# A change to a kernel

A Trainium2 kernel in raw Bass. Each change is traced through the code before it is run; then its result is given, and at the end why.

## The inputs

From the reference program:

~~~python
kernel_name = 'mk_adj_resnorm_d2_adj_r2_2e3fe5'
~~~

The reference program's inputs, by name, type and shape:

~~~text
x: float32 [5120, 64]
adj: float32 [5120, 5120]
L0_gnn_W_u: float32 [64, 64]
L0_gnn_diag_u: float32 [2048]
L0_gnn_par_u: float32 [2]
L0_gnn_W_i: float32 [64, 64]
L0_gnn_diag_i: float32 [3072]
L0_gnn_par_i: float32 [2]
L0_gnn_ln_gamma: float32 [64]
L0_gnn_ln_beta: float32 [64]
L1_gnn_weights: float32 [4, 64, 64]
L1_gnn_bias: float32 [64]
~~~

## The kernel

This version passes the check below. Parts that the changes do not touch are left out, as marked.

~~~python
import numpy as np
import concourse.bass as bass
import concourse.mybir as mybir
from concourse.alu_op_type import AluOpType as ALU
F32 = mybir.dt.float32
ACT = mybir.ActivationFunctionType
N, D = 5120, 64
USERS = 2048
P = 128
BLK = 512
# ... lines 11 to 17 stand in the diff
LO, HI = slice(0, D), slice(D, 2 * D)
def unit_of(s, i):
    return NB * s + (i if s % 2 == 0 else NB - 1 - i)
def row_of(u):
    return u // NB, (u % NB if (u // NB) % 2 == 0 else NB - 1 - u % NB)
UNITS = 4 * NB
def row_blocks(s, i):
    if s == 0 and i < PLAIN:
        return ([("single", j, LO, -1) for j in range(i, PLAIN)]
                + [("pair", j, None, unit_of(0, j)) for j in range(i)])
    if s == 0:
        return ([("pair", j, None, unit_of(0, j)) for j in range(PLAIN)]
                + [("single", j, HI, unit_of(0, j)) for j in range(PLAIN, i)])
    if s == 1:
        return ([("single", i, HI, unit_of(0, i))]
                + [("pair", j, None, unit_of(1, j)) for j in range(NB - 1, i, -1)])
# ... lines 34 to 40 stand in the diff
    return j == NB - 1
def dve_sums(u):
    return row_of(u) != (3, 0)
def act_sums(u):
    s, i = row_of(u)
    return {0: i >= PLAIN, 1: i < PLAIN + 1, 2: True, 3: True}[s]
def act_saves(u):
    return row_of(u)[0] < 3 and has("pair", u)
def dve_saves(u):
    s, i = row_of(u)
    return s == 0 and i > PLAIN
# ... lines 52 to 63 stand in the diff
    def link(self, ins):
# ... lines 65 to 76 stand in the diff
    with ctx:
        def sb(name, shape):
            return ctx.enter_context(nc.sbuf_tensor(name, shape, F32))
        def sem(name):
            return ctx.enter_context(nc.semaphore(name))
        ring = sb("ring", [P, RING, SUB, BLK])
        kept = sb("kept", [P, NB, SUB, BLK])
        ops = sb("ops", [P, TILES, 2 * D])
        acc = sb("acc", [P, TILES, D])
        save = sb("save", [P, NB, BLK])
# ... lines 87 to 107 stand in the diff
        plain_used = sem("plain_used")
        fused_done = sem("fused_done")
        turned_a, turned_d = sem("turned_a"), sem("turned_d")
        kept_a, kept_d = sem("kept_a"), sem("kept_d")
        col_out = sem("col_out")
        col_turned = sem("col_turned")
        col_ready = sem("col_ready")
        h_done = sem("h_done")
        h_saved = sem("h_saved")
        blocks_used = sem("blocks_used")
        row_done = sem("row_done")
        sum_a, sum_d = sem("sum_a"), sem("sum_d")
        saved_a, saved_d = sem("saved_a"), sem("saved_d")
        row_turned = sem("row_turned")
        row_ready = sem("row_ready")
        pair_turned = sem("pair_turned")
        feat_ready = sem("feat_ready")
        proj_done = sem("proj_done")
        proj_used = sem("proj_used")
        var_ready, rstd_ready = sem("var_ready"), sem("rstd_ready")
        dve_step = sem("dve_step")
# ... lines 129 to 183 stand in the diff
                for a in range(SUB):
                    ins = nc.tensor.matmul(bank[into][LO if a % 2 == 0 else HI, :], lhs(a), rhs(a),
                                           start=first and a < 2, stop=last and a >= 2)
                return ins
            def transposes(into, src):
# ... lines 189 to 266 stand in the diff
                    pe.wait_ge(row_ready, u + 1)
# ... lines 268 to 279 stand in the diff
                if w:
                    pe.wait_ge(feat_ready, w)
                else:
                    pe.wait_ge(kept_a, EACH * ALL_H)
# ... lines 284 to 311 stand in the diff
                        pe.wait_ge(sum_d, upto(dve_sums, v))
                        pe.wait_ge(saved_a, upto(act_saves, v))
# ... lines 314 to 399 stand in the diff
                    act.wait_ge(pair_turned, w + 1)
                    if w:
                        act.wait_ge(proj_done, w)
# ... lines 403 to 425 stand in the diff
                    elif s == 2:
                        ins = copy(into[HI], single_bank[HI, :])
                    elif i:
                        ins = copy(into[LO], single_bank[LO, :])
                    else:
                        ins = copy(into, single_bank[:, :])
                    ins.then_inc(sum_a, 1)
                if act_saves(u):
                    act.wait_ge(sum_d, upto(dve_sums, u))
                    if upto(act_sums, u):
                        act.wait_ge(sum_a, upto(act_sums, u))
                    if dve_saves(u):
                        ins = copy(save[:, i, :], single_bank[:, :])
                    elif s == 1:
                        ins = copy(save[LO, i, :], pair_bank[LO, :])
# ... lines 441 to 448 stand in the diff
        @block.vector
        def _(dve):
            steps = Steps(dve, dve_step)
# ... lines 452 to 523 stand in the diff
                norms += 1
                for a in range(SUB):
                    ins = nc.vector.bn_stats(stats[:, a, :], src[:, a, :])
                link(ins)
                for a in range(SUB):
                    ins = nc.vector.bn_aggr(mv[:, a, :], stats[:, a, :])
                link(ins)
                nc.vector.tensor_scalar(veps[:, :], mv[:, :, 1], EPS, None, ALU.add).then_inc(var_ready, 1)
                dve.wait_ge(rstd_ready, norms)
                for a in range(SUB):
                    ins = nc.vector.tensor_scalar(to[:, a, :], src[:, a, :], mv[:, a, 0:1], rstd[:, a:a + 1],
                                                  ALU.subtract, ALU.mult)
                return ins
# ... lines 537 to 571 stand in the diff
                        found = (s == 1 and i > 0) or (s == 2 and i < NB - 1) or s == 3
                        first = single_bank[part, :]
                        if found:
                            dve.wait_ge(saved_a, upto(act_saves, unit_of(s - 1, i)))
                            if s == 1 and i > PLAIN:
                                dve.wait_ge(saved_d, upto(dve_saves, unit_of(s - 1, i)))
                    if found:
                        ins = add(into[part], first, save[part, i, :])
                    else:
                        ins = nc.vector.tensor_copy(into[part], first)
                    if has("pair", u) and not (s == 0 and i >= PLAIN):
                        link(ins)
                        ins = add(into[end], pair_bank[end, :], into[end])
                    ins.then_inc(sum_d, 1)
                if dve_saves(u):
# ... lines 587 to 611 stand in the diff
        def _(pool):
            nc.gpsimd.memset(minus_half[:, :], -0.5).then_inc(const_step, 1)
            nc.gpsimd.memset(ident[:, :], 0.0).then_inc(const_step, 1)
# ... lines 615 to 620 stand in the diff
def kernel(x, adj, L0_gnn_W_u, L0_gnn_diag_u, L0_gnn_par_u, L0_gnn_W_i, L0_gnn_diag_i, L0_gnn_par_i,
           L0_gnn_ln_gamma, L0_gnn_ln_beta, L1_gnn_weights, L1_gnn_bias):
    import concourse.bacc as bacc
    from concourse.bass_utils import run_bass_kernel_spmd
    nc = bacc.Bacc("TRN2", target_bir_lowering=False, num_devices=1, dynamic_dma_scratch_size=1024)
    lay = np.ascontiguousarray
    x, adj = np.asarray(x), np.asarray(adj)
    def blocks(m):
        return lay(m.reshape(NB, SUB, P, NB, BLK).transpose(3, 0, 2, 1, 4)).reshape(NB * NB, P, SUB * BLK)
    def by_partition(v):
# ... lines 631 to 637 stand in the diff
        "gamma": lay(L0_gnn_ln_gamma), "beta": lay(L0_gnn_ln_beta),
        "bias": lay(L1_gnn_bias), "weights": lay(L1_gnn_weights),
    }
    t = {name: nc.dram_tensor(name, a.shape, F32, kind="ExternalInput").ap() for name, a in arrays.items()}
    out = nc.dram_tensor("out", (P, TILES, D), F32, kind="ExternalOutput").ap()
# ... lines 643 to 646 left out
~~~

## The check

Each version is built for the chip and then run in the instruction-level simulator with its race detector on. The run must end, and the outputs must be finite and agree with the reference within bounds. A version can fail by a data race, a semaphore race, a deadlock, NaN or inf, wrong values, a read of memory that it has not written, or a refusal by the build. The simulator fills memory that was never written with NaN and refuses most reads of bytes that still belong to an earlier tile.

## Change 1, to the kernel above

~~~diff
--- before.py
+++ after.py
@@ -11,7 +11,7 @@
 SUB = BLK // P
 NB = N // BLK
 TILES = N // P
-FUSED = 4
+FUSED = 3
 PLAIN = NB - FUSED
 RING = NB
 EPS = 1e-5
@@ -34,7 +34,18 @@
     if s == 2:
         return ([("single", i, LO, unit_of(1, i))]
                 + [("pair", j, None, unit_of(2, j)) for j in range(i)])
-    return [("single", j, HI, unit_of(2, j)) for j in range(NB - 1, i - 1, -1)]
+    js = list(range(NB - 1, i - 1, -1))
+    if i == NB - 2:
+        js.reverse()
+    return [("single", j, HI, unit_of(2, j)) for j in js]
+AHEAD = {NB: (NB + 1, NB + 2), 2 * NB: (2 * NB + 1, 2 * NB + 2), 3 * NB: (3 * NB + 1,)}
+EARLY = {u for rows in AHEAD.values() for u in rows}
+def sweep_order():
+    for u in range(UNITS):
+        for v in AHEAD.get(u, ()):
+            yield v, 0
+        for m in range(u in EARLY, len(row_blocks(*row_of(u)))):
+            yield u, m
 def has(kind, u):
     return any(b[0] == kind for b in row_blocks(*row_of(u)))
 def stays(j):
@@ -52,12 +63,19 @@
 def upto(flag, u):
     return sum(flag(v) for v in range(u + 1))
 def projection(u):
-    s, i = row_of(u)
-    return {1: 0, 3: NB}[s] + u % NB
-TURN = 2 * NB
+    return u - NB
+def projections_in(u):
+    if u == 2 * NB:
+        return [u - 2, u - 1]
+    return [u - 2] if NB <= u - 2 < 2 * NB - 2 else []
+LANES = 3
+LAST = PLAIN - 1
+assert PLAIN == 2 * FUSED + 1
 COLS = NB
 ALL_H = FUSED * NB
+ALL_PLAIN = 2 * NB * FUSED
 EACH = SUB // 2
+ZEROED = 2
 class Steps:
     def __init__(self, eng, sem):
         self.eng, self.sem, self.base, self.n = eng, sem, 0, 0
@@ -65,12 +83,6 @@
         self.n += 1
         ins.then_inc(self.sem, 1)
         self.eng.wait_ge(self.sem, self.base + self.n)
-def projections_in(u):
-    if u == 2 * NB:
-        return [u - 2, u - 1]
-    if u == UNITS:
-        return [u - 2, u - 1]
-    return [u - 2] if NB <= u - 2 < 2 * NB - 2 or 3 * NB <= u - 2 else []
 def build(nc, a_nat, a_tr, x, xT, w_u, w_i, diag, par_u, par_i, gamma, beta, bias, weights, out):
     from contextlib import ExitStack
     ctx = ExitStack()
@@ -87,21 +99,32 @@
         sums = sb("sums", [P, 2, BLK])
         tmp = sb("tmp", [P, SUB, D])
         work = sb("work", [P, SUB, D])
-        result = sb("result", [P, SUB, D])
         pfused = sb("pfused", [P, SUB, D])
+        result = pfused
         feat = sb("feat", [P, BLK])
         ident = sb("ident", [P, P])
-        w10_sb, w32_sb = sb("w10_sb", [P, D]), sb("w32_sb", [P, D])
-        wu_sb, wi_sb = sb("wu_sb", [D, D]), sb("wi_sb", [D, D])
+        w_pair = sb("w_pair", [P, 2 * D])
+        w_z = sb("w_z", [P, 2 * D])
+        w_w = sb("w_w", [P, 2 * D])
+        w_ui = sb("w_ui", [P, 2 * D])
         gamma_sb, beta_sb, bias_sb = sb("gamma_sb", [P, D]), sb("beta_sb", [P, D]), sb("bias_sb", [P, D])
         diag_sb, par_sb, coef = sb("diag_sb", [P, TILES]), sb("par_sb", [P, 4]), sb("coef", [P, 2])
         stats, mv = sb("stats", [P, SUB, 6]), sb("mv", [P, SUB, 2])
         veps, rstd, minus_half = sb("veps", [P, SUB]), sb("rstd", [P, SUB]), sb("minus_half", [P, SUB])
-        xT_sb = save[0:D].rearrange("p b c -> p (b c)")
+        xT_sb = save[:, 0:NB // 2, :].rearrange("p b c -> p (b c)")
+        w10_in, w32_in = tmp[:, 0, :], tmp[:, 1, :]
         bank = [ctx.enter_context(nc.psum_tensor(f"bank{n}", [P, BLK], F32)) for n in range(8)]
         PAIR_BANK, TURN_BANK, PROJ_BANK = 4, 6, 7
+        COL_BANK = 3
+        def single_bank_of(u):
+            return (u + 1) % 4
+        def column_sum(lane):
+            return feat[:, :] if lane == 2 else sums[:, lane, :]
         loaded = [sem(f"loaded{n}") for n in range(RING)]
+        xT_in, x_in = sem("xT_in"), sem("x_in")
+        w_in = sem("w_in")
         inputs_in = sem("inputs_in")
+        weights_ready = sem("weights_ready")
         const_step = sem("const_step")
         xw_done = sem("xw_done")
         e_ready = sem("e_ready")
@@ -129,55 +152,61 @@
         result_ready = sem("result_ready")
         stored = sem("stored")
         block = ctx.enter_context(nc.Block())
-        INPUTS = 15
+        INPUTS = 13
         NORMS = 3 * NB
-        def slot_of(b, fused):
-            return (2 * b + (not fused)) % RING
+        GROUPS = TILES // SUB // 2
+        def slot_of(b, lane):
+            return (LANES * b + lane) % RING
+        def loads_of(q, b, lane):
+            return LANES * NB // RING * q + (LANES * b + lane) // RING + 1
+        def plain_count(q, b, lane):
+            return 2 * NB * q + 2 * b + lane
         @block.sync
         def _(sp):
             def load(slot, src):
                 sp.dma_start(ring[:, slot], src).then_inc(loaded[slot], 16)
-            def wait_used(q, b, fused):
-                if fused:
+            def wait_used(q, m):
+                b, lane = m // LANES, m % LANES
+                if lane:
+                    sp.wait_ge(plain_used, plain_count(q, b, lane))
+                else:
                     sp.wait_ge(turned_d, EACH * (NB * q + b + 1))
-                else:
-                    sp.wait_ge(plain_used, NB * q + b + 1)
-            back = RING // 2
             def turn(q, first):
-                for b in range(NB):
-                    for fused in (True, False):
-                        if b >= back:
-                            wait_used(q, b - back, fused)
-                        elif not first:
-                            wait_used(q - 1, b + NB - back, fused)
-                        col = q + PLAIN if fused else q
-                        load(slot_of(b, fused), a_nat[bass.ds(col * NB + b, 1)].rearrange("o p c -> p (o c)")
-                             .rearrange("p (a c) -> p a c", a=SUB))
+                for m in range(LANES * NB):
+                    b, lane = m // LANES, m % LANES
+                    if m >= RING:
+                        wait_used(q, m - RING)
+                    elif not first:
+                        wait_used(q - 1, m + LANES * NB - RING)
+                    col = 2 * q + lane - 1 if lane else q + PLAIN
+                    load(slot_of(b, lane), a_nat[bass.ds(col * NB + b, 1)].rearrange("o p c -> p (o c)")
+                         .rearrange("p (a c) -> p a c", a=SUB))
+            sp.dma_start(xT_sb, xT).then_inc(xT_in, 16)
+            sp.dma_start(acc[:, :, :], x).then_inc(x_in, 16)
             turn(0, True)
             with sp.Fori(1, FUSED) as q:
                 turn(q, False)
-            for c in range(FUSED, PLAIN):
-                for b in range(NB):
-                    if c == FUSED:
-                        wait_used(FUSED - 1, NB - back + b // 2, b % 2 == 0)
-                    else:
-                        wait_used(c - 1, b, False)
-                    load(b, a_nat[c * NB + b].rearrange("p (a c) -> p a c", a=SUB))
+            for b in range(NB):
+                wait_used(FUSED - 1, LANES * NB - RING + b)
+                load(b, a_nat[LAST * NB + b].rearrange("p (a c) -> p a c", a=SUB))
             gone = []
-            for u in range(UNITS):
-                s, i = row_of(u)
-                row = row_blocks(s, i)
-                for m, (kind, j, half, need) in enumerate(row):
-                    if stays(j):
-                        continue
-                    n = len(gone)
-                    if n < RING:
-                        wait_used(PLAIN - 1, n, False)
-                    else:
-                        sp.wait_ge(*gone[n - RING])
-                    load(n % RING, a_tr[i * NB + j].rearrange("p (a c) -> p a c", a=SUB))
-                    done = sum(g[0] is blocks_used for g in gone)
-                    gone.append((row_done, u + 1) if m == len(row) - 1 else (blocks_used, done + 1))
+            counted = 0
+            for u, m in sweep_order():
+                i, row = row_of(u)[1], row_blocks(*row_of(u))
+                j = row[m][1]
+                if stays(j):
+                    continue
+                n = len(gone)
+                if n < RING:
+                    sp.wait_ge(plain_used, ALL_PLAIN + n + 1)
+                else:
+                    sp.wait_ge(*gone[n - RING])
+                load(n % RING, a_tr[i * NB + j].rearrange("p (a c) -> p a c", a=SUB))
+                if m == len(row) - 1:
+                    gone.append((row_done, u + 1))
+                else:
+                    counted += 1
+                    gone.append((blocks_used, counted))
         @block.tensor
         def _(pe):
             def single(into, lhs, rhs, first=True, last=True):
@@ -189,78 +218,72 @@
                 for a in range(SUB):
                     ins = nc.tensor.transpose(bank[into][:, a * P:(a + 1) * P], src(a), ident[:, :])
                 return ins
-            pe.wait_ge(inputs_in, 16 * INPUTS)
-            for g in range(TILES // 8):
-                w = wu_sb if g * 8 * P < USERS else wi_sb
-                for t in range(8):
-                    tile = g * 8 + t
-                    ins = nc.tensor.matmul(bank[g][:, t * D:(t + 1) * D],
-                                           xT_sb[:, tile * P:(tile + 1) * P], w[:, :], start=True, stop=True)
+            pe.wait_ge(xT_in, 16)
+            pe.wait_ge(w_in, 16 * 4)
+            for g in range(GROUPS):
+                if g >= 4:
+                    pe.wait_ge(e_ready, 2 * (g - 3))
+                for a in range(SUB):
+                    t = SUB * g + a
+                    for n, half in enumerate((LO, HI)):
+                        ins = nc.tensor.matmul(bank[2 * (g % 4) + n][:, a * P:(a + 1) * P],
+                                               xT_sb[half, t * P:(t + 1) * P], w_ui[half, :],
+                                               start=True, stop=True)
                 ins.then_inc(xw_done, 1)
-            pe.wait_ge(e_ready, TILES // 8)
+            pe.wait_ge(e_ready, 2 * GROUPS)
             pe.wait_ge(const_step, 3)
             def column_block(b, slot, at, into):
                 pe.wait_ge(loaded[slot], at)
                 return single(into, lambda a: ops[:, SUB * b + a, HI], lambda a: ring[:, slot, a, :],
                               b == 0, b == NB - 1)
-            def turn_column(k, which):
+            def turn_column(k, lane, first):
                 pe.wait_ge(col_out, k + 1)
-                transposes(2 + which, lambda a: sums[:, which, a * P:(a + 1) * P]).then_inc(col_turned, 1)
-            def add_h(q, b, first):
+                if not first:
+                    pe.wait_ge(col_ready, k)
+                transposes(COL_BANK, lambda a: column_sum(lane)[:, a * P:(a + 1) * P]).then_inc(col_turned, 1)
+            def add_h(q, b):
                 if b == 0:
-                    pe.wait_ge(col_ready, 2 * q + 1)
+                    pe.wait_ge(col_ready, LANES * q + 1)
                 pe.wait_ge(kept_a, EACH * (NB * q + b + 1))
                 pe.wait_ge(kept_d, EACH * (NB * q + b + 1))
-                if not (first and b < 2):
-                    pe.wait_ge(h_saved, NB * q + b - 1)
+                pe.wait_ge(h_saved, ZEROED + NB * q + b - 1)
                 single(PAIR_BANK + b % 2, lambda a: pfused[:, a, :],
                        lambda a: kept[:, b, a, :]).then_inc(h_done, 1)
             def turn_block(q, b, slices, first):
                 for k in slices:
                     if not (first and b == 0 and k < 2):
                         pe.wait_ge(kept_d if k % 2 else kept_a, EACH * (NB * q + b) + k // 2)
-                    transposes(TURN_BANK + k % 2, lambda a: ring[:, slot_of(b, True), a, k * P:(k + 1) * P]
+                    transposes(TURN_BANK + k % 2, lambda a: ring[:, slot_of(b, 0), a, k * P:(k + 1) * P]
                                ).then_inc(turned_d if k % 2 else turned_a, 1)
-            def turn(q, nth):
-                first = nth == 0
+            def turn(q, first):
                 for b in range(NB):
-                    at = 16 * (2 * q + 2 * b // RING + 1)
                     if b == 0 and not first:
-                        pe.wait_ge(col_out, 2 * q)
-                    ins = column_block(b, slot_of(b, True), at, 0)
-                    if b == NB - 1:
-                        ins.then_inc(fused_done, 1)
-                    if b and not first:
-                        add_h(q - 1, b - 1, nth == 1)
-                    if b:
-                        turn_block(q, b - 1, (0, 1), first)
-                    column_block(b, slot_of(b, False), at, 1).then_inc(plain_used, 1)
-                    if b == 0 and not first:
-                        turn_column(2 * q - 2, 0)
-                        turn_column(2 * q - 1, 1)
-                    if b:
-                        turn_block(q, b - 1, (2, 3), first)
+                        pe.wait_ge(col_out, LANES * q)
+                    for lane in range(LANES):
+                        ins = column_block(b, slot_of(b, lane), 16 * loads_of(q, b, lane), lane)
+                        if lane:
+                            ins.then_inc(plain_used, 1)
+                        elif b == NB - 1:
+                            ins.then_inc(fused_done, 1)
+                        if b == 0 and not first:
+                            turn_column(LANES * (q - 1) + lane, lane, lane == 0 and isinstance(q, int))
+                        if b and lane == 0 and not first:
+                            add_h(q - 1, b - 1)
+                        if b and lane < 2:
+                            turn_block(q, b - 1, (2 * lane, 2 * lane + 1), first)
                 if not first:
-                    add_h(q - 1, NB - 1, nth == 1)
+                    add_h(q - 1, NB - 1)
                 turn_block(q, NB - 1, range(SUB), first)
-            turn(0, 0)
-            turn(1, 1)
-            with pe.Fori(2, FUSED) as q:
-                turn(q, 2)
-            for c in range(FUSED, PLAIN):
-                k = FUSED + c
-                pe.wait_ge(col_out, k - 1)
-                for b in range(NB):
-                    at = 16 * (2 * FUSED + c - FUSED + 1)
-                    column_block(b, b, at, k % 2).then_inc(plain_used, 1)
-                    if b == 0 and c == FUSED:
-                        turn_column(k - 2, 0)
-                    if b == 0:
-                        turn_column(k - 1, (k - 1) % 2)
-                    if b and c == FUSED:
-                        add_h(FUSED - 1, b - 1, False)
-                if c == FUSED:
-                    add_h(FUSED - 1, NB - 1, False)
+            turn(0, True)
+            with pe.Fori(1, FUSED) as q:
+                turn(q, False)
+            for b in range(NB):
+                column_block(b, b, 16 * (LANES * FUSED + 1), 0).then_inc(plain_used, 1)
+                if b < LANES:
+                    turn_column(LANES * (FUSED - 1) + b, b, False)
+                if b:
+                    add_h(FUSED - 1, b - 1)
+            add_h(FUSED - 1, NB - 1)
             state = {"n": 0, "ready": 0}
             def need_row(u):
                 if u + 1 > state["ready"]:
@@ -268,12 +291,24 @@
                     state["ready"] = u + 1
             def turn_last(u):
                 if u == 0:
-                    return turn_column(COLS - 1, 1)
+                    return turn_column(COLS - 1, 0, False)
                 v = u - 1
+                into = single_bank_of(v)
                 pe.wait_ge(sum_d, upto(dve_sums, v))
-                pe.wait_ge(sum_a, upto(act_sums, v)) if upto(act_sums, v) else None
-                pe.wait_ge(saved_a, upto(act_saves, v)) if upto(act_saves, v) else None
-                transposes(v % 4, lambda a: sums[:, v % 2, a * P:(a + 1) * P]).then_inc(row_turned, 1)
+                if upto(act_sums, v):
+                    pe.wait_ge(sum_a, upto(act_sums, v))
+                if upto(act_saves, v):
+                    pe.wait_ge(saved_a, upto(act_saves, v))
+                if v < 2 * NB:
+                    ins = transposes(into, lambda a: sums[:, v % 2, a * P:(a + 1) * P])
+                else:
+                    if v == 2 * NB:
+                        pe.wait_ge(weights_ready, 3)
+                    for a in range(SUB):
+                        ins = nc.tensor.matmul(bank[into][:, a * P:(a + 1) * P],
+                                               sums[:, v % 2, a * P:(a + 1) * P],
+                                               (w_z if v < 3 * NB else w_w)[:, :], start=True, stop=True)
+                ins.then_inc(row_turned, 1)
             def project_turn(v):
                 w, i = projection(v), row_of(v)[1]
                 need_row(v)
@@ -284,28 +319,35 @@
                 transposes(TURN_BANK, lambda a: ops[:, SUB * i + a, :]).then_inc(pair_turned, 1)
             def project(v):
                 w = projection(v)
-                weights = w10_sb if w < NB else w32_sb
+                if w == 0:
+                    pe.wait_ge(weights_ready, 3)
                 pe.wait_ge(feat_ready, w + 1)
                 if w:
                     pe.wait_ge(proj_used, w)
                 else:
                     pe.wait_ge(kept_d, EACH * ALL_H)
                 for a in range(SUB):
-                    ins = nc.tensor.matmul(bank[PROJ_BANK][:, a * D:(a + 1) * D], feat[:, a * P:(a + 1) * P],
-                                           weights[:, :], start=True, stop=True)
+                    ins = nc.tensor.matmul(bank[PROJ_BANK][:, a * P:(a + 1) * P], feat[:, a * P:(a + 1) * P],
+                                           w_pair[:, :], start=True, stop=True)
                 ins.then_inc(proj_done, 1)
-            for u in range(UNITS):
+            begun, turned, emitted = set(), set(), {}
+            order = list(sweep_order())
+            for n, (u, m) in enumerate(order):
                 s, i = row_of(u)
                 row = row_blocks(s, i)
-                if u >= 4:
-                    need_row(u - 4)
-                elif u < 2:
-                    pe.wait_ge(col_out, COLS - 1 + u)
-                else:
-                    pe.wait_ge(col_ready, COLS - 3 + u)
+                kind, j, half, need = row[m]
+                ahead = u in EARLY and m == 0
                 singles = [m for m, b in enumerate(row) if b[0] == "single"]
                 pairs = [m for m, b in enumerate(row) if b[0] == "pair"]
-                if pairs:
+                if u not in begun:
+                    begun.add(u)
+                    if u >= 4:
+                        need_row(u - 4)
+                    elif u == 2:
+                        pe.wait_ge(col_ready, COLS)
+                    else:
+                        pe.wait_ge(col_out, COLS)
+                if pairs and m == pairs[0]:
                     before = [v for v in range(u) if v % 2 == u % 2 and has("pair", v)]
                     if before:
                         v = before[-1]
@@ -314,86 +356,88 @@
                         if upto(dve_saves, v):
                             pe.wait_ge(saved_d, upto(dve_saves, v))
                     else:
-                        pe.wait_ge(h_saved, ALL_H)
-                turned, project_at = False, None
-                for m, (kind, j, half, need) in enumerate(row):
-                    if not turned and (m == 1 or need == u - 1):
+                        pe.wait_ge(h_saved, ZEROED + ALL_H)
+                project_now = []
+                if not ahead:
+                    if u not in turned and (emitted.get(u) or need == u - 1):
+                        turned.add(u)
                         turn_last(u)
-                        turned = True
-                        todo = projections_in(u)
-                        for v in todo[:-1]:
+                        project_now = projections_in(u)
+                        for v in project_now[:-1]:
                             project_turn(v)
                             project(v)
-                        if todo:
-                            project_turn(todo[-1])
-                            project_at = m
-                    if need >= 0:
-                        need_row(need)
-                    if s == 0 and kind == "single" and half == LO:
-                        pe.wait_ge(col_ready, COLS if j == PLAIN - 1 else COLS - 1)
-                    if stays(j):
-                        block_of = lambda a: kept[:, i, a, :]
-                    else:
-                        slot, times = state["n"] % RING, state["n"] // RING
-                        pe.wait_ge(loaded[slot], 16 * (NB + times + 1))
-                        block_of = lambda a: ring[:, slot, a, :]
-                        state["n"] += 1
-                    if kind == "single":
-                        ins = single(u % 4, lambda a: ops[:, SUB * j + a, half], block_of,
-                                     m == singles[0], m == singles[-1])
-                    else:
-                        for a in range(SUB):
-                            ins = nc.tensor.matmul(bank[PAIR_BANK + u % 2][:, :], ops[:, SUB * j + a, :],
-                                                   block_of(a), start=m == pairs[0] and a == 0,
-                                                   stop=m == pairs[-1] and a == SUB - 1)
-                    if m == len(row) - 1:
-                        ins.then_inc(row_done, 1)
-                    elif not stays(j):
-                        ins.then_inc(blocks_used, 1)
-                    if project_at == m:
-                        project(projections_in(u)[-1])
-                        project_at = None
+                        if project_now:
+                            project_turn(project_now[-1])
+                    emitted[u] = emitted.get(u, 0) + 1
+                if need >= 0:
+                    need_row(need)
+                if s == 0 and kind == "single" and half == LO:
+                    pe.wait_ge(col_ready, COLS if j == LAST else COLS - 1)
+                if stays(j):
+                    block_of = lambda a: kept[:, i, a, :]
+                else:
+                    slot, times = state["n"] % RING, state["n"] // RING
+                    pe.wait_ge(loaded[slot], 16 * (NB + times + 1))
+                    block_of = lambda a: ring[:, slot, a, :]
+                    state["n"] += 1
+                if kind == "single":
+                    ins = single(single_bank_of(u), lambda a: ops[:, SUB * j + a, half], block_of,
+                                 m == singles[0], m == singles[-1])
+                else:
+                    for a in range(SUB):
+                        ins = nc.tensor.matmul(bank[PAIR_BANK + u % 2][:, :], ops[:, SUB * j + a, :],
+                                               block_of(a), start=m == pairs[0] and a == 0,
+                                               stop=m == pairs[-1] and a == SUB - 1)
+                if m == len(row) - 1:
+                    ins.then_inc(row_done, 1)
+                elif not stays(j):
+                    ins.then_inc(blocks_used, 1)
+                if project_now:
+                    project(project_now[-1])
+                if m == len(row) - 1 and u not in turned:
+                    turned.add(u)
+                    turn_last(u)
             turn_last(UNITS)
-            for v in projections_in(UNITS):
-                project_turn(v)
-                project(v)
         @block.scalar
         def _(act):
             def bc(v):
                 return v.partition_broadcast(P)
-            for to, src in ((xT_sb, xT), (wu_sb[:, :], w_u), (wi_sb[:, :], w_i), (acc[:, :, :], x),
-                            (diag_sb[:, 0:USERS // P], diag[0]), (diag_sb[:, USERS // P:], diag[1]),
+            for n, half in enumerate((LO, HI)):
+                act.dma_start(w_ui[half, LO], w_u).then_inc(w_in, 16)
+                act.dma_start(w_ui[half, HI], w_i).then_inc(w_in, 16)
+            for to, src in ((diag_sb[:, 0:USERS // P], diag[0]), (diag_sb[:, USERS // P:], diag[1]),
                             (par_sb[:, 0:2], bc(par_u)), (par_sb[:, 2:4], bc(par_i)),
                             (gamma_sb[:, :], bc(gamma)), (beta_sb[:, :], bc(beta)), (bias_sb[:, :], bc(bias)),
-                            (w10_sb[LO, :], weights[1]), (w10_sb[HI, :], weights[0]),
-                            (w32_sb[LO, :], weights[3]), (w32_sb[HI, :], weights[2])):
+                            (w10_in[LO], weights[1]), (w10_in[HI], weights[0]),
+                            (w32_in[LO], weights[3]), (w32_in[HI], weights[2])):
                 act.dma_start(to, src).then_inc(inputs_in, 16)
+            for to, w in ((w_z, 2), (w_w, 3)):
+                act.dma_start(to[:, HI], weights[w].unsqueeze(0).to_broadcast([2, D, D])).then_inc(inputs_in, 16)
             def copy(to, src):
                 return nc.scalar.activation(to, src, ACT.Copy)
-            def column_out(k, which, done, at):
+            def column_out(k, lane, done, at, first=False):
                 act.wait_ge(done, at)
-                if not (isinstance(k, int) and k < 2):
-                    act.wait_ge(col_turned, k - 1)
-                copy(sums[:, which, :], bank[which][:, :]).then_inc(col_out, 1)
+                if not first:
+                    act.wait_ge(col_turned, k - LANES + 1)
+                copy(column_sum(lane), bank[lane][:, :]).then_inc(col_out, 1)
             def keep(q, b, k):
                 act.wait_ge(turned_a, EACH * (NB * q + b) + k // 2 + 1)
                 copy(kept[:, b, k, :], bank[TURN_BANK][:, :]).then_inc(kept_a, 1)
-            def turn(q):
+            def turn(q, first):
                 for b in range(NB - 1):
                     if b == NB - 2:
-                        column_out(2 * q, 0, fused_done, q + 1)
+                        column_out(LANES * q, 0, fused_done, q + 1, first)
                     keep(q, b, 0)
                     if b == NB - 2:
-                        column_out(2 * q + 1, 1, plain_used, NB * (q + 1))
+                        column_out(LANES * q + 1, 1, plain_used, plain_count(q, NB - 1, 1), first)
                     keep(q, b, 2)
+                column_out(LANES * q + 2, 2, plain_used, plain_count(q, NB - 1, 2), first)
                 keep(q, NB - 1, 0)
                 keep(q, NB - 1, 2)
-            act.wait_ge(e_ready, TILES // 8)
-            turn(0)
+            turn(0, True)
             with act.Fori(1, FUSED) as q:
-                turn(q)
-            for c in range(FUSED, PLAIN):
-                column_out(FUSED + c, (FUSED + c) % 2, plain_used, NB * (c + 1))
+                turn(q, False)
+            column_out(COLS - 1, 0, plain_used, ALL_PLAIN + NB)
             def feats(u):
                 for v in projections_in(u):
                     w = projection(v)
@@ -403,23 +447,23 @@
                     copy(feat[:, :], bank[TURN_BANK][:, :]).then_inc(feat_ready, 1)
             def store(v):
                 i = row_of(v)[1]
-                act.wait_ge(result_ready, projection(v) - NB + 1)
+                act.wait_ge(result_ready, v - 3 * NB + 1)
                 act.dma_start(out[:, SUB * i:SUB * (i + 1), :], result[:, :, :]).then_inc(stored, 16)
             for u in range(UNITS):
                 s, i = row_of(u)
                 feats(u)
-                if u >= 3 * NB + 3:
-                    store(u - 3)
+                if u >= 3 * NB + 2:
+                    store(u - 2)
                 act.wait_ge(row_done, u + 1)
                 if u < 2:
-                    act.wait_ge(col_turned, COLS - 1 + u)
+                    act.wait_ge(col_turned, COLS)
                 else:
                     act.wait_ge(row_turned, u - 1)
-                single_bank, pair_bank = bank[u % 4], bank[PAIR_BANK + u % 2]
+                single_bank, pair_bank = bank[single_bank_of(u)], bank[PAIR_BANK + u % 2]
                 into = sums[:, u % 2, :]
                 if act_sums(u):
                     if s == 0:
-                        act.wait_ge(h_saved, ALL_H)
+                        act.wait_ge(h_saved, ZEROED + ALL_H)
                         ins = copy(into[HI], save[HI, i, :])
                     elif s == 1:
                         ins = copy(into[LO], single_bank[LO, :])
@@ -441,8 +485,6 @@
                     else:
                         ins = copy(save[HI, i, :], pair_bank[HI, :])
                     ins.then_inc(saved_a, 1)
-            store(UNITS - 3)
-            feats(UNITS)
             store(UNITS - 2)
             store(UNITS - 1)
             act.wait_ge(stored, 16 * NB)
@@ -452,72 +494,84 @@
             link = steps.link
             add = lambda to, a, b: nc.vector.tensor_tensor(to, a, b, ALU.add)
             mul = lambda to, a, b: nc.vector.tensor_tensor(to, a, b, ALU.mult)
+            def over_rows(v, n=SUB):
+                return v[:, :].unsqueeze(1).to_broadcast([P, n, D])
             dve.wait_ge(inputs_in, 16 * INPUTS)
             mul(coef[:, 0:1], par_sb[:, 0:1], par_sb[:, 1:2])
             link(mul(coef[:, 1:2], par_sb[:, 2:3], par_sb[:, 3:4]))
             for n, part in enumerate((diag_sb[:, 0:USERS // P], diag_sb[:, USERS // P:])):
                 ins = nc.vector.tensor_scalar(part, part, coef[:, n:n + 1], None, ALU.mult)
             link(ins)
-            for g in range(TILES // 8):
-                part = slice(8 * g, 8 * g + 8)
-                scaled = sums[:, g % 2, :].rearrange("p (t d) -> p t d", d=D)
+            dve.wait_ge(x_in, 16)
+            for g in range(GROUPS):
                 dve.wait_ge(xw_done, g + 1)
-                link(mul(scaled, bank[g][:, :].rearrange("p (t d) -> p t d", d=D),
-                         diag_sb[:, part].unsqueeze(2).to_broadcast([P, 8, D])))
-                add(ops[:, part, HI], scaled, acc[:, part, :]).then_inc(e_ready, 1)
+                for n in range(2):
+                    at = SUB * (g + GROUPS * n)
+                    part = slice(at, at + SUB)
+                    product = bank[2 * (g % 4) + n][:, :].rearrange("p (a f) -> p a f", f=2 * D)
+                    link(mul(work[:, :, :], product[:, :, LO if at * P < USERS else HI],
+                             diag_sb[:, part].unsqueeze(2).to_broadcast([P, SUB, D])))
+                    add(ops[:, part, HI], work[:, :, :], acc[:, part, :]).then_inc(e_ready, 1)
+                    dve.wait_ge(e_ready, 2 * g + n + 1)
+            nc.vector.scalar_tensor_tensor(acc[:, :, :], acc[:, :, :], 2.0, over_rows(beta_sb, TILES),
+                                           ALU.mult, ALU.add)
+            dve.wait_ge(const_step, 3)
+            for half in (LO, HI):
+                nc.vector.tensor_tensor(w_pair[:, half], w10_in, w32_in, ALU.subtract)
+            nc.vector.tensor_scalar(w_w[:, LO], w_w[:, HI], 2.0, None, ALU.mult)
+            link(nc.vector.tensor_scalar(w_z[:, HI], w_z[:, HI], 2.0, None, ALU.mult))
+            nc.vector.tensor_copy(w_w[:, HI], w_w[:, LO]).then_inc(weights_ready, 1)
+            add(w_z[:, LO], ident[:, LO], ident[:, HI]).then_inc(weights_ready, 1)
+            nc.vector.tensor_copy(veps[:, :], w_pair[:, 0:SUB]).then_inc(weights_ready, 1)
+            dve.wait_ge(weights_ready, 3)
             def halves(n):
                 v = bank[n][:, :].rearrange("p (a f) -> p a f", f=2 * D)
                 return v[:, :, LO], v[:, :, HI]
-            def fold_column(k, which, col, fused):
+            def fold_column(k, col, fused):
                 dve.wait_ge(col_turned, k + 1)
-                low, high = halves(2 + which)
+                low, high = halves(COL_BANK)
                 link(nc.vector.tensor_copy(tmp[:, :, :], high))
                 if fused:
                     add(pfused[:, :, :], low, tmp[:, :, :])
                 add(ops[:, bass.ds(SUB * col, SUB), LO], low, tmp[:, :, :]).then_inc(col_ready, 1)
                 dve.wait_ge(col_ready, k + 1)
-            def save_h(q, b, first):
+            def save_h(q, b):
                 dve.wait_ge(h_done, NB * q + b + 1)
-                share = bank[PAIR_BANK + b % 2][:, :]
-                if first:
-                    ins = nc.vector.tensor_copy(save[:, b, :], share)
-                else:
-                    dve.wait_ge(h_saved, NB * (q - 1) + b + 1)
-                    ins = add(save[:, b, :], share, save[:, b, :])
-                ins.then_inc(h_saved, 1)
+                dve.wait_ge(h_saved, ZEROED + NB * q + b)
+                add(save[:, b, :], bank[PAIR_BANK + b % 2][:, :], save[:, b, :]).then_inc(h_saved, 1)
             def keep(q, b, k):
                 dve.wait_ge(turned_d, EACH * (NB * q + b) + k // 2 + 1)
                 nc.vector.tensor_copy(kept[:, b, k, :], bank[TURN_BANK + 1][:, :]).then_inc(kept_d, 1)
-            def turn(q, nth):
+            def turn(q, first):
                 for b in range(NB):
-                    if b == 0 and nth:
-                        fold_column(2 * q - 2, 0, PLAIN + q - 1, True)
-                        fold_column(2 * q - 1, 1, q - 1, False)
+                    if b == 0 and not first:
+                        for lane in range(LANES):
+                            fold_column(LANES * (q - 1) + lane, 2 * (q - 1) + lane - 1 if lane else
+                                        PLAIN + q - 1, lane == 0)
                     if b:
-                        if nth:
-                            save_h(q - 1, b - 1, nth == 1)
+                        if not first:
+                            save_h(q - 1, b - 1)
                         keep(q, b - 1, 1)
                         keep(q, b - 1, 3)
-                if nth:
-                    save_h(q - 1, NB - 1, nth == 1)
+                if not first:
+                    save_h(q - 1, NB - 1)
                 keep(q, NB - 1, 1)
                 keep(q, NB - 1, 3)
-            turn(0, 0)
-            turn(1, 1)
-            done, per = steps.n, 2
-            with dve.Fori(2, FUSED) as q:
-                steps.base, steps.n = done + per * (q - 2), 0
-                turn(q, 2)
+            turn(0, True)
+            done, per = steps.n, LANES
+            with dve.Fori(1, FUSED) as q:
+                steps.base, steps.n = done + per * (q - 1), 0
+                turn(q, False)
                 assert steps.n == per
-            steps.base, steps.n = 0, done + per * (FUSED - 2)
-            fold_column(2 * FUSED - 2, 0, NB - 1, True)
-            fold_column(2 * FUSED - 1, 1, FUSED - 1, False)
+            steps.base, steps.n = 0, done + per * (FUSED - 1)
             for b in range(NB):
-                save_h(FUSED - 1, b, False)
-            for c in range(FUSED, PLAIN):
-                fold_column(FUSED + c, (FUSED + c) % 2, c, False)
-            def over_rows(v):
-                return v[:, :].unsqueeze(1).to_broadcast([P, SUB, D])
+                if b < LANES:
+                    q = FUSED - 1
+                    fold_column(LANES * q + b, 2 * q + b - 1 if b else PLAIN + q, b == 0)
+                if b:
+                    save_h(FUSED - 1, b - 1)
+            save_h(FUSED - 1, NB - 1)
+            fold_column(COLS - 1, LAST, False)
             norms = 0
             def norm(to, src):
                 nonlocal norms
@@ -537,35 +591,25 @@
             def use_projection(v):
                 w, i = projection(v), row_of(v)[1]
                 rows = slice(SUB * i, SUB * (i + 1))
-                product = bank[PROJ_BANK][:, 0:SUB * D].rearrange("p (a d) -> p a d", d=D)
                 dve.wait_ge(proj_done, w + 1)
-                if w < NB:
-                    link(add(acc[:, rows, :], product, over_rows(bias_sb)))
-                    add(acc[:, rows, :], acc[:, rows, :], ops[:, rows, HI]).then_inc(proj_used, 1)
-                    dve.wait_ge(proj_used, w + 1)
-                else:
-                    if w > NB:
-                        dve.wait_ge(result_ready, w - NB)
-                    add(work[:, :, :], product, acc[:, rows, :]).then_inc(proj_used, 1)
-                    dve.wait_ge(proj_used, w + 1)
-                    if w > NB:
-                        dve.wait_ge(stored, 16 * (w - NB))
-                    norm(result, work).then_inc(result_ready, 1)
+                link(add(acc[:, rows, :], halves(PROJ_BANK)[0], over_rows(bias_sb)))
+                add(acc[:, rows, :], acc[:, rows, :], ops[:, rows, HI]).then_inc(proj_used, 1)
+                dve.wait_ge(proj_used, w + 1)
             for u in range(UNITS):
                 s, i = row_of(u)
                 rows = slice(SUB * i, SUB * (i + 1))
                 dve.wait_ge(row_done, u + 1)
                 if u < 2:
-                    dve.wait_ge(col_turned, COLS - 1 + u)
+                    dve.wait_ge(col_turned, COLS)
                 else:
                     dve.wait_ge(row_turned, u - 1)
-                single_bank, pair_bank = bank[u % 4], bank[PAIR_BANK + u % 2]
+                single_bank, pair_bank = bank[single_bank_of(u)], bank[PAIR_BANK + u % 2]
                 into = sums[:, u % 2, :]
                 if dve_sums(u):
                     end = (LO, HI, LO, HI)[s]
                     part = slice(0, P) if s == 0 and i < PLAIN or s == 1 and i > PLAIN else end
                     if s == 0:
-                        dve.wait_ge(h_saved, ALL_H)
+                        dve.wait_ge(h_saved, ZEROED + ALL_H)
                         found = True
                         first = pair_bank[LO, :] if i >= PLAIN else single_bank[:, :]
                     else:
@@ -587,25 +631,31 @@
                     dve.wait_ge(saved_a, upto(act_saves, u))
                     add(save[HI, i, :], pair_bank[HI, :], save[HI, i, :]).then_inc(saved_d, 1)
                 dve.wait_ge(row_turned, u + 1)
-                low, high = halves(u % 4)
-                link(nc.vector.tensor_copy(tmp[:, :, :], high))
-                if s == 1:
+                low, high = halves(single_bank_of(u))
+                t0, sum_of = ops[:, rows, HI], acc[:, rows, :]
+                if s < 2:
+                    link(nc.vector.tensor_copy(tmp[:, :, :], high))
+                if s == 0:
+                    v = work[:, :, :]
+                    link(add(v, low, tmp[:, :, :]))
+                    link(norm(v, v))
+                    link(mul(v, v, over_rows(gamma_sb)))
+                    link(add(v, v, sum_of))
+                    norm(t0, v).then_inc(row_ready, 1)
+                elif s == 1:
                     add(ops[:, rows, LO], low, tmp[:, :, :]).then_inc(row_ready, 1)
-                else:
-                    link(add(work[:, :, :], low, tmp[:, :, :]))
-                if s == 0:
-                    w_ = work[:, :, :]
-                    link(norm(w_, w_))
-                    link(mul(w_, w_, over_rows(gamma_sb)))
-                    link(add(w_, w_, over_rows(beta_sb)))
-                    link(add(w_, w_, acc[:, rows, :]))
-                    link(add(w_, w_, acc[:, rows, :]))
-                    norm(ops[:, rows, HI], w_).then_inc(row_ready, 1)
-                elif s > 1:
-                    was = HI if s == 2 else LO
-                    nc.vector.scalar_tensor_tensor(ops[:, rows, was], work[:, :, :], 2.0, ops[:, rows, was],
-                                                   ALU.mult, ALU.subtract).then_inc(row_ready, 1)
+                elif s == 2:
+                    add(sum_of, high, sum_of)
+                    nc.vector.scalar_tensor_tensor(t0, low, 2.0, t0, ALU.mult, ALU.subtract
+                                                   ).then_inc(row_ready, 1)
+                else:
+                    add(work[:, :, :], high, sum_of).then_inc(row_ready, 1)
+                    if u > 3 * NB:
+                        dve.wait_ge(stored, 16 * (u - 3 * NB))
                 dve.wait_ge(row_ready, u + 1)
+                if s == 3:
+                    norm(result, work).then_inc(result_ready, 1)
+                    dve.wait_ge(result_ready, u - 3 * NB + 1)
                 for v in projections_in(u + 1):
                     use_projection(v)
         @block.gpsimd
@@ -615,6 +665,9 @@
             pool.wait_ge(const_step, 2)
             nc.gpsimd.affine_select(out=ident[:, :], in_=ident[:, :], compare_op=ALU.not_equal, fill=1.0,
                                     base=0, pattern=[[-1, P]], channel_multiplier=1).then_inc(const_step, 1)
+            pool.wait_ge(xw_done, GROUPS)
+            for part in (slice(0, NB // 2), slice(NB // 2, NB)):
+                nc.gpsimd.memset(save[:, part, :], 0.0).then_inc(h_saved, 1)
             with pool.Fori(0, NORMS) as n:
                 pool.wait_ge(var_ready, n + 1)
                 nc.gpsimd.tensor_tensor(rstd[:, :], veps[:, :], minus_half[:, :], ALU.pow).then_inc(rstd_ready, 1)
@@ -631,7 +684,7 @@
         return lay(v.reshape(-1, P).T)
     arrays = {
         "a_nat": blocks(adj), "a_tr": blocks(adj.T),
-        "x": lay(x.reshape(TILES, P, D).transpose(1, 0, 2)), "xT": lay(x.T),
+        "x": lay(x.reshape(TILES, P, D).transpose(1, 0, 2)), "xT": lay(x.reshape(2, N // 2, D).transpose(0, 2, 1)).reshape(P, N // 2),
         "w_u": lay(L0_gnn_W_u), "w_i": lay(L0_gnn_W_i),
         "diag_u": by_partition(np.asarray(L0_gnn_diag_u)), "diag_i": by_partition(np.asarray(L0_gnn_diag_i)),
         "par_u": lay(L0_gnn_par_u), "par_i": lay(L0_gnn_par_i),
~~~

### Trace

1. Hunks in order, with no judgement yet.
- Constants: `FUSED = 3`, so PLAIN is 7.
- Row 8 of sweep 3 is reversed. `sweep_order`, AHEAD and EARLY move some blocks earlier.
- `projections_in` shrinks. LANES, LAST and ZEROED are new.
- SBUF: `result` aliases `pfused`. w_pair, w_z, w_w and w_ui replace four weight tiles. xT_sb covers save blocks 0-4 on all partitions. w10_in and w32_in lie in `tmp`.
- PSUM: column transposes go to bank 3, and a row uses bank `(u + 1) % 4`.
- SP: three lanes per turn over ten slots.
- PE: xw products, turns, the last column and the sweep are rewritten.
- ACT: inputs, column_out and store timing.
- DVE: xw, weights, fold, save_h and the end of each row. Pool: zeroing of `save`. Host: xT layout.

2. Space. Removed: result 1024 B and four tiles of 256 B, 2048 B in all. Added: four tiles of 512 B, 2048 B. The total does not move. PSUM stays at eight banks.

3. Products. GROUPS = 40/4/2 = 5. g=0 writes banks 0,1; g=3 writes 6,7; g=4 writes 0,1 again after `e_ready >= 2`, the two adds of g=0. LO and HI row tiles go to different banks, as the PSUM rule on row tiles asks. DVE tiles are `SUB * (g + GROUPS * n)`: 0..16 and 20..36. Tile 16 is node 2048, so `at * P < USERS` picks W_i there correctly. Host row 64+d, column c is node 2560+c, feature d, which matches. w_ui has four DMAs and PE waits 64. INPUTS: 2+2+3+4+2 = 13.

4. New weight DMA: `act.dma_start(to[:, HI], weights[w].unsqueeze(0).to_broadcast([2, D, D]))`. The destination is [128, 64] and the source [2, 64, 64]. Element counts are both 8192, the order agrees, and a source may repeat. Whether the builder wants equal ranks is not printed, and the Trainium skill does not say. It stays a residual risk.

5. Algebra. T2 = 2AT1 - T0 and T3 = 2AT2 - T1 give T0(W0-W2) + T1(W1-W3) + AT1·2W2 + AT2·2W3. w10_in minus w32_in holds W1-W3 in LO and W0-W2 in HI, against ops [T1|T0]. w_z LO adds the two identity halves (the fold), and its HI is 2W2 stacked. w_w is 2W3 in both halves; the HI copy follows the link. acc becomes 2x+beta, which replaces the three old adds. Values agree. Each DVE operation has at most one PSUM tensor.

6. Ring. Load m goes to slot m%10, and `loads_of` = 3q+(3b+lane)//10+1. q=0,b=9,lane=2 gives slot 9, load 3. In q=1, m=0 waits for m'=20 (b=6, lane 2): plain_used 14, the last user of slot 0. Lane 0 waits turned_d for k=3, which follows k=2 on PE, and matmuls complete in order. The last column: slots 0..9 with `16 * 10`, after nine loads. The sweep starts at 16*11 and SP waits 60+n+1. Counts agree.

7. Turns. Could PE overwrite column banks early? In the Fori, `col_out >= 3q` covers banks 0-2. The last column lost its col_out wait: column_block b=0 writes bank 0 at once. ACT must have done column_out(6). PE's preceding turn_block(2,9) waited kept_a >= 59, that is keep(2,9,0), which ACT issues after all three column_outs; ScalarE is strict FIFO. That closes it. Bank 3: each turn_column waits `col_ready >= k`; k=0 waits 0, after e_ready 10.

8. column_out k waits col_turned k-2, so transpose k-3 has left that buffer. For k=9 it waits 7; PE turns column 6 at b=0 of the last column. Feat (lane 2) is next written by feats, after pair_turned, later on PE than column 8. `per` = 3 links, one for each fold; the assertion holds.

9. h_saved. Pool adds 2 after `xw_done >= 5`, so xT has been read. DVE's first add waits 2, hence no DVE increment can stand in for a memset. PE waits 2+10q+b-1: 1, 2, then 3 for bank 4's second use, DVE's first save. The end is 32, as all readers wait. pfused for q+1 is written only after DVE saw h_done for block 9 of the turn before.

10. Sweep order. At u=10: (11,0) bank 0 after row 7, (12,0) bank 1 after row 8, then (10,0) bank 3; turn of row 9 in bank 2. All distinct. Turn of row 8 was issued in row 9, so need_row(8) can be met. Row 12: block 1 needs row 10, turned in row 11; block 2 turns row 11 first. At u=20: banks 2, 3, 1, with turn 19 in bank 0. Needs are 18, 17, 19.

11. At u=30: (31,0) is j=8, need 28, bank 0; (30,0) triggers turn 29. Row 31 block 1 has need 29, not 30, and no emission, so its turn falls to the final branch, `if m == len(row) - 1 and u not in turned`. Row 30 is then turned. Row 32 turns 31 at m=1. Early blocks never end a row, so row_done stays ordered, and SP counts blocks_used over the same sequence.

12. Row 0: need -1 equals u-1, so column 9 turns before the first block; col_out 10 was waited. Row 2 uses bank 3 and waits col_ready 10; row 3 uses bank 0, freed by col_out 10. j=6 waits all ten columns, the rest nine (k=8 is column 5).

13. Projections. At u=20, PE projects 18, turns 19, runs (20,0), then projects 19; DVE takes both before row 20, so T0 is still in ops HI. PE's transpose of 19 precedes row_done 21. The matmul fills 128 columns per a, exactly one bank; DVE takes half 0.

14. Results. DVE row 31 increments row_ready, then waits stored 16. ACT issues store(30) at the start of u=32, after its row 31 copy, which needs only row_done 32 and row_turned 30. Row 39 waits 144; store(38) stands after ACT's loop and needs result_ready 9 only. No cycle. Norms: 20+10 = 30 = NORMS.

15. Weighing. Every counted wait agrees with its increments, and no finding stands. The riskiest new access is bank 0 in the last column without a col_out wait; PE's wait `EACH * (NB * q + b) + k // 2` on kept_a closes it. The rank mismatch of the weight DMA is the main doubt. The forecast is a pass.

Verdict before the run: it passes the check (chance of passing: 80 in 100).

### Result

The version passed the check.

## Why change 1 passed

A near version deadlocked:

~~~text
DeadlockException: Deadlock detected!
simulate(): machine quiescent with 30 timeline(s) still parked — deadlock:
  Core 0: PE waits for ACT, ACT waits for PE.
  The program has branches, so an instruction said to be still to come may never run.
  Core 0: PE is stuck at I-3397 (Matmult, kernel.py:225): feat_ready (Sem138) is 10 and must be >= 20. ACT I-4209 (Activation, kernel.py:423) would add 1, but comes 
~~~

From that version to this one:

~~~diff
--- before.py
+++ after.py
@@ -84,10 +84,4 @@
         ins.then_inc(self.sem, 1)
         self.eng.wait_ge(self.sem, self.base + self.n)
-def projections_in(u):
-    if u == 2 * NB:
-        return [u - 2, u - 1]
-    if u == UNITS:
-        return [u - 2, u - 1]
-    return [u - 2] if NB <= u - 2 < 2 * NB - 2 or 3 * NB <= u - 2 else []
 def build(nc, a_nat, a_tr, x, xT, w_u, w_i, diag, par_u, par_i, gamma, beta, bias, weights, out):
     from contextlib import ExitStack
~~~

The easiest place to break is the set of rows that still get a projection. `projection(v)` is now `u - NB`, and its feature steps run for rows 10 to 19 only, as w 0 to 9. The new `projections_in` names no row of sweep 2 or 3; their products come from `w_z` and `w_w` in `turn_last`.

The near version still had the old `def projections_in(u)` after the class `Steps`. By Python's rule a later module-level definition replaces the earlier one, so rows 30 and up were projected again. At u = 32 it returns [30], and w is 20. PE's `if w: pe.wait_ge(feat_ready, w)` in `project_turn` then asks for 20, while ten projections have left `feat_ready` at 10. This is the message's "is 10 and must be >= 20".

The increment it needs comes from ACT's `feats`, which first waits `pair_turned` for w + 1 = 21. PE would raise that only by the transposes behind its own wait. The message says the same: "PE waits for ACT, ACT waits for PE". That row 30 is the one is likely: it follows from the 20, as the message names no row.

Removing the old definition keeps w at 0 to 9, so each wait on `feat_ready` asks for at most 10 and has its increments. The rule comes from the code; the message confirms the cycle.

The trace in hindsight. The forecast was right. Step 13 comes nearest: it follows rows 18 and 19 through their projections at u = 20. 

The trace left a gap, though. Step 1 says only that `projections_in` "shrinks"; no step notes that the old definition stood later in the file and had to go, or checks that sweep 3 asks for no `feat_ready` above 10. The riskiest place it named, bank 0 in the last column, is truly closed by the wait for 59 on `kept_a`, but the near version broke elsewhere.

Step 4 left open whether the builder takes the weight DMA with unequal ranks; the pass settles that for the build and the simulator. A run on the chip is not run.

To carry over. When a change redefines a helper that several engines' instruction streams call and renumbers its index, check that no older definition of the same name stands later in the file, and that each index it yields has increments for its semaphore waits.
